# First hand-synchronised five-engine kernel: sparse edge attention over a graph, a normalised adjacency product, and two layer norms

A Trainium2 kernel in raw Bass, reviewed for correctness before it was run.

## The reference

~~~python
import numpy as np
import jax
import jax.numpy as jnp
def _softmax(x, axis=-1):
    return jax.nn.softmax(x, axis=axis)
def _gelu(x):
    return jax.nn.gelu(x, approximate=True)
def _silu(x):
    return jax.nn.silu(x)
def _sigmoid(x):
    return jax.nn.sigmoid(x)
def _layernorm(x, axis=-1, eps=1e-05):
    m = jnp.mean(x, axis=axis, keepdims=True)
    v = jnp.var(x, axis=axis, keepdims=True)
    return (x - m) / jnp.sqrt(v + eps)
def _scatter_add(tgt, idx, src, axis=0):
    return tgt.at[idx].add(src)
def _segment_sum(src, seg, n):
    return jax.ops.segment_sum(src, seg, n)
kernel_name = 'mk_adj_resnorm_d2_adj_r2_372e08'
def setup_inputs(seed: int=0):
    np.random.seed(seed)
    _w = jnp.asarray
    def _rec_inputs():
        import jax
        import jax.numpy as jnp
        _gk = jax.random.key(seed)
        x = -0.0004776 + 1.001 * jax.random.normal(jax.random.fold_in(_gk, 1), (1354, 512), jnp.float32)
        _a = jax.random.bernoulli(jax.random.fold_in(_gk, 2), 0.0118168, (1354, 1354))
        _a = jnp.logical_or(_a, jnp.eye(1354, dtype=bool))
        _af = _a.astype(jnp.float32)
        adj = _af
        return (x, adj)
    x, adj = _rec_inputs()
    def _L0_gnn_setup():
        import jax, jax.numpy as jnp
        import numpy as np
        N, H, E, HEADS = (1500, 512, 10000, 8)
        DK = H // HEADS
        key = jax.random.key(seed)
        k1, k2, k3, k4 = jax.random.split(key, 4)
        inst_feature = jax.random.normal(k1, (N, H), dtype=jnp.float32)
        rel_pair_index = jax.random.randint(k2, (E, 2), 0, N, dtype=jnp.int64)
        agg = jnp.zeros((N, N), dtype=jnp.float32)
        agg = agg.at[rel_pair_index[:, 0], rel_pair_index[:, 1]].set(1.0)
        agg = agg.at[jnp.arange(N), jnp.arange(N)].set(1.0)
        std = float(np.sqrt(2.0 / (H + DK)))
        Wq = jax.random.normal(k3, (H, H), dtype=jnp.float32) * std
        Wk = jax.random.normal(k4, (H, H), dtype=jnp.float32) * std
        bq = jnp.zeros((H,), dtype=jnp.float32)
        bk = jnp.zeros((H,), dtype=jnp.float32)
        return {'inst_feature': inst_feature, 'aggregator_matrix': agg, 'rel_pair_index': rel_pair_index, 'Wq': Wq, 'bq': bq, 'Wk': Wk, 'bk': bk}
    _L0_gnn_all = _L0_gnn_setup()
    _L0_gnn_in = {k: v for k, v in _L0_gnn_all.items() if k in ('rel_pair_index', 'Wq', 'bq', 'Wk', 'bk')}
    del _L0_gnn_all
    def _L1_gnn_setup():
        import jax, jax.numpy as jnp
        import numpy as np
        N = 4096
        D = 512
        def adjacent_mat(adj):
            adj = adj + jnp.eye(adj.shape[0], dtype=adj.dtype)
            deg = jnp.sum(adj, axis=1)
            dinv = jnp.where(deg > 0, deg ** (-0.5), 0.0).astype(adj.dtype)
            return dinv[:, None] * adj * dinv[None, :]
        key = jax.random.key(seed)
        k1, k2 = jax.random.split(key)
        x = jax.random.normal(k1, (N, D), dtype=jnp.float32)
        Coefficient2 = 1e-08 * jnp.ones((N, N), dtype=jnp.float32)
        A = jax.random.uniform(k2, (N, N), dtype=jnp.float32)
        return {'x': x, 'Coefficient2': Coefficient2, 'A': A}
    _L1_gnn_all = _L1_gnn_setup()
    _L1_gnn_in = {k: v for k, v in _L1_gnn_all.items() if k in ()}
    del _L1_gnn_all
    return {'x': x, 'adj': adj, 'L0_gnn_rel_pair_index': _L0_gnn_in['rel_pair_index'], 'L0_gnn_Wq': _L0_gnn_in['Wq'], 'L0_gnn_bq': _L0_gnn_in['bq'], 'L0_gnn_Wk': _L0_gnn_in['Wk'], 'L0_gnn_bk': _L0_gnn_in['bk']}
def reference(x, adj, L0_gnn_rel_pair_index, L0_gnn_Wq, L0_gnn_bq, L0_gnn_Wk, L0_gnn_bk):
    import jax
    import jax.numpy as jnp
    def _L0_gnn_ref(inst_feature, aggregator_matrix, rel_pair_index, Wq, bq, Wk, bk):
        import jax, jax.numpy as jnp
        import numpy as np
        N, H, E, HEADS = (1500, 512, 10000, 8)
        DK = H // HEADS
        n = inst_feature.shape[0]
        sub = rel_pair_index[:, 0]
        obj = rel_pair_index[:, 1]
        q = (inst_feature[sub] @ Wq.T + bq).reshape(-1, HEADS, DK)
        k = (inst_feature[obj] @ Wk.T + bk).reshape(-1, HEADS, DK)
        att = ((q * k).sum(-1) / np.sqrt(DK)).T.astype(inst_feature.dtype)
        scores = jnp.zeros((HEADS, n, n), dtype=inst_feature.dtype)
        scores = scores.at[:, sub, obj].set(att)
        mask = (1.0 - aggregator_matrix).astype(bool)
        scores = jnp.where(mask[None], -jnp.inf, scores)
        di = jnp.arange(n)
        scores = scores.at[:, di, di].set(1e-07)
        attn = jax.nn.softmax(scores, axis=2)
        aggregator_factor = attn.sum(axis=0) / HEADS
        return aggregator_factor @ inst_feature
    def _L1_gnn_ref(x, Coefficient2, A):
        import jax, jax.numpy as jnp
        import numpy as np
        N = 4096
        D = 512
        def adjacent_mat(adj):
            adj = adj + jnp.eye(adj.shape[0], dtype=adj.dtype)
            deg = jnp.sum(adj, axis=1)
            dinv = jnp.where(deg > 0, deg ** (-0.5), 0.0).astype(adj.dtype)
            return dinv[:, None] * adj * dinv[None, :]
        A_c = jax.lax.stop_gradient(A)
        adj = adjacent_mat((A_c + A_c.T) * 0.5)
        y = Coefficient2 @ adj
        y = y @ x
        return y
    x = _layernorm(x + _L0_gnn_ref(x, adj, L0_gnn_rel_pair_index, L0_gnn_Wq, L0_gnn_bq, L0_gnn_Wk, L0_gnn_bk), axis=-1)
    x = _layernorm(x + _L1_gnn_ref(x, adj, adj), axis=-1)
    return x
_drawn_inputs = setup_inputs
def setup_inputs(seed=0):
    import zlib
    import numpy as np
    out = dict(_drawn_inputs(seed))
    spreads = {'L0_gnn_bq': (0.0, 0.8), 'L0_gnn_bk': (0.0, 0.8)}
    factors = {'L0_gnn_Wq': 4.81, 'L0_gnn_Wk': 4.595}
    for name, (base, spread) in spreads.items():
        noise = np.random.default_rng([zlib.crc32(name.encode()), seed]).standard_normal(out[name].shape)
        drawn = base * np.exp(spread * noise) if base else spread * noise
        out[name] = jnp.asarray(drawn.astype(out[name].dtype))
    for name, factor in factors.items():
        out[name] = (out[name] * factor).astype(out[name].dtype)
    return out
~~~

## The kernel

A first version; none has passed the check yet.

The kernel avoids the dense per-head score matrices. It keeps only the pairs that the adjacency admits, packs them into tiles of 128 slots, and computes their scores, row maxima and softmax weights. The zero-score entries are covered by a split-precision product of the adjacency with x. The second layer runs as two products, with A + Aᵀ + 2I and then with A, on hi/lo fp16 terms. Every engine runs its own program in a raw block, ordered only by explicit semaphores, with loops whose trip count is read from the data.

~~~python
import concourse.bass as bass
from concourse import mybir
from concourse.alu_op_type import AluOpType as ALU
from contextlib import ExitStack
ACT = mybir.ActivationFunctionType
AX = mybir.AxisListType
f32, bf16, f16, i32 = mybir.dt.float32, mybir.dt.bfloat16, mybir.dt.float16, mybir.dt.int32
P = 128
N, H = 1354, 512
HEADS = 8
DK = H // HEADS
E = 10000
C = -(-N // P)
NP = C * P
TAIL = N - (C - 1) * P
EC = -(-E // P)
EFULL = E // EC
EREST = E - EFULL * EC
HC = H // P
STAGES = 3
DIAG = 1e-7
EPS = 1e-5
FAR = 1e30
XS, ZS = 2048.0, 64.0
GROUP_A = list(range(0, 6))
GROUP_B = list(range(6, C))
PIECES = [(0, 4), (4, 8), (8, C)]
class Steps:
    def __init__(self, eng, sem, base=0):
        self.eng, self.sem, self.base, self.n = eng, sem, base, 0
    def __call__(self, instruction):
        instruction.then_inc(self.sem, 1)
        self.n += 1
        self.eng.wait_ge(self.sem, self.base + self.n)
LOOP1_STEPS, LOOP2_STEPS, LOOP3_STEPS = 23, 10, 5
def build(nc, x, adj_t, pairs, wq_t, bq, wk_t, bk, out):
    ctx = ExitStack()
    with ctx:
        ctx.enter_context(nc.allow_non_contiguous_dma(reason="the adjacency's diagonal"))
        def sb(name, shape, dt):
            return ctx.enter_context(nc.sbuf_tensor(name, shape, dt))
        def sem(name):
            return ctx.enter_context(nc.semaphore(name))
        at = sb("at", [P, C, NP], f16)
        bm = sb("bm", [P, C, NP], f16)
        xs = sb("xs", [P, C, H], f32)
        h = sb("h", [P, C, H], f32)
        parts = sb("parts", [P, 3 * C * H], bf16)
        stage = sb("stage", [P, STAGES * NP], f32)
        gath = sb("gath", [P, 2, H], f32)
        gath_t = sb("gath_t", [P, 2, HC, P], f32)
        biases = sb("biases", [1, 2, H], f32)
        xp = parts[:, :].rearrange("p (s c d) -> p s c d", s=3, c=C)
        words = parts[:, :].bitcast(f32)
        onehot = parts[:, 0:EC * P].bitcast(f16).rearrange("p (c s) -> p c s", s=P)
        w0 = EC * P // 2
        rows_e = words[:, w0:w0 + NP]
        rows_t = words[:, w0 + NP:w0 + 2 * NP].rearrange("p (c s) -> p c s", c=C)
        diag = words[:, 0:9 * P].rearrange("p (h s) -> p h s", h=9)
        far = words[:, 1152:1152 + 1024].rearrange("p (h s) -> p h s", h=HEADS)
        prod = words[:, 2176:2176 + H]
        k_sb = words[:, 2688:2688 + H]
        xt = parts[:, 0:2 * C * H].bitcast(f16).rearrange("p (s c d) -> p s c d", s=2, c=C)
        zt = xs[:, :, :].bitcast(f16).rearrange("p c d -> p (c d)").rearrange("p (s c d) -> p s c d", s=2, c=C)
        stg = stage[:, :].rearrange("p (s n) -> p s n", s=STAGES)
        w_sb = stage[:, 0:2 * HC * H].rearrange("p (w c n) -> p w c n", w=2, c=HC)
        ident = sb("ident", [P, P], f32)
        ident16 = sb("ident16", [P, P], f16)
        ones = sb("ones", [P, P], f32)
        ones16 = sb("ones16", [P, P], f16)
        before = sb("before", [P, P], f32)
        above16 = sb("above16", [P, P], f16)
        node_row = sb("node_row", [P, NP], f16)
        slot_row = sb("slot_row", [P, P], f16)
        node_id = sb("node_id", [P, C], f32)
        slot_id = sb("slot_id", [P, EC], f32)
        spare = sb("spare", [P, 2], f32)
        raw = sb("raw", [P, EC, 2], i32)
        pf = sb("pf", [P, EC, 2], f32)
        pg = sb("pg", [P, EC, 2], f32)
        ok = sb("ok", [P, EC], f32)
        ok2 = sb("ok2", [P, EC], f32)
        at_idx = sb("at_idx", [P, EC], i32)
        kept = sb("kept", [P, EC], f32)
        code = sb("code", [P, EC, 3], f16)
        rank = sb("rank", [P, EC], f32)
        rank16 = sb("rank16", [P, EC], f16)
        onecol = sb("onecol", [P, EC], f32)
        total16 = sb("total16", [P, 1], f16)
        base = sb("base", [P, 2], f32)
        count_i = sb("count_i", [P, 2], i32)
        tiles_i = sb("tiles_i", [P, 1], i32)
        slots = sb("slots", [P, EC, 4], f32)
        own_idx = sb("own_idx", [P, EC], i32)
        scores = sb("scores", [P, EC, HEADS], f32)
        weights = sb("weights", [P, EC, 9], f32)
        so = sb("so", [P, 4], f32)
        so_i = sb("so_i", [P, 2], i32)
        slot_f = sb("slot_f", [P, 1], f32)
        idx_i = sb("idx_i", [P, 1], i32)
        tmp = sb("tmp", [P, 4], f32)
        same = sb("same", [P, P], f32)
        same2 = sb("same2", [P, P], f32)
        s8 = sb("s8", [P, 9], f32)
        r8 = sb("r8", [P, 9], f32)
        owner = sb("owner", [P, 1], f32)
        m_tab = sb("m_tab", [P, C, HEADS], f32)
        z_tab = sb("z_tab", [P, C, 9], f32)
        q_tab = sb("q_tab", [P, C, 9], f32)
        e_diag = sb("e_diag", [P, C, HEADS], f32)
        e_zero = sb("e_zero", [P, C, HEADS], f32)
        zz = sb("zz", [P, C, HEADS], f32)
        c_tab = sb("c_tab", [P, C], f32)
        d_tab = sb("d_tab", [P, C], f32)
        a_ii = sb("a_ii", [P, C], f32)
        row3 = sb("row3", [P, C, 3], f32)
        row_a = sb("row_a", [P, C], f32)
        deg = sb("deg", [P, C], f32)
        dinv = sb("dinv", [P, C], f32)
        dinv_x = sb("dinv_x", [P, C], f32)
        dinv_z = sb("dinv_z", [P, C], f32)
        stats = sb("stats", [P, C, 6], f32)
        mv = sb("mv", [P, C, 2], f32)
        std = sb("std", [P, C], f32)
        rstd = sb("rstd", [P, C], f32)
        nmr = sb("nmr", [P, C], f32)
        eps_c = sb("eps_c", [P, 1], f32)
        ps = ctx.enter_context(nc.psum_tensor("ps", [P, 8, 512], f32))
        owners = nc.dram_tensor("owners", [N * N + P, 1], f32).ap()
        pads = sem("pads")
        pairs_in = sem("pairs_in")
        x_in = sem("x_in")
        aii_in = sem("aii_in")
        bias_in = sem("bias_in")
        w_in = sem("w_in")
        stage_in = [sem(f"stage_in{i}") for i in range(STAGES)]
        at_ready = sem("at_ready")
        consts = sem("consts")
        pool_step = sem("pool_step")
        pool_passed = sem("pool_passed")
        idx_ready = sem("idx_ready")
        kept_in = sem("kept_in")
        x_first = sem("x_first")
        x_rest = sem("x_rest")
        x_second = sem("x_second")
        x_third = sem("x_third")
        ax_done = sem("ax_done")
        ax_out = sem("ax_out")
        a_piece = sem("a_piece")
        a_out = sem("a_out")
        bm_ready = sem("bm_ready")
        deg_ready = sem("deg_ready")
        root_ready = sem("root_ready")
        v_step = sem("v_step")
        base_in = sem("base_in")
        base_done = sem("base_done")
        tiles_ready = sem("tiles_ready")
        l1_step = sem("l1_step")
        l1_onehot = sem("l1_onehot")
        l1_packed = sem("l1_packed")
        l1_idx = sem("l1_idx")
        l1_own = sem("l1_own")
        l1_sub = sem("l1_sub")
        l1_obj = sem("l1_obj")
        l1_turned = sem("l1_turned")
        l1_turned_sb = sem("l1_turned_sb")
        l1_k = sem("l1_k")
        l1_q = sem("l1_q")
        l1_k_sb = sem("l1_k_sb")
        l1_subdiag = sem("l1_subdiag")
        l1_subrow = sem("l1_subrow")
        l1_sdiag = sem("l1_sdiag")
        l1_srow = sem("l1_srow")
        l1_max = sem("l1_max")
        l1_table = sem("l1_table")
        l1_tile = sem("l1_tile")
        l2_step = sem("l2_step")
        l2_own = sem("l2_own")
        l2_diag = sem("l2_diag")
        l2_row = sem("l2_row")
        l2_rows_t = sem("l2_rows_t")
        l2_m = sem("l2_m")
        l2_arg = sem("l2_arg")
        l2_exp = sem("l2_exp")
        l2_weights = sem("l2_weights")
        l2_table = sem("l2_table")
        l2_tile = sem("l2_tile")
        exp_arg = sem("exp_arg")
        exp_done = sem("exp_done")
        cax_in = sem("cax_in")
        cax_done = sem("cax_done")
        q_ready = sem("q_ready")
        l3_step = sem("l3_step")
        l3_obj = sem("l3_obj")
        l3_diag = sem("l3_diag")
        l3_row = sem("l3_row")
        l3_rows_t = sem("l3_rows_t")
        l3_q = sem("l3_q")
        l3_v = sem("l3_v")
        l3_done = sem("l3_done")
        l3_added = sem("l3_added")
        l3_tile = sem("l3_tile")
        var0 = sem("var0")
        std0 = sem("std0")
        x1_ready = sem("x1_ready")
        xt_hi = sem("xt_hi")
        xt_lo = sem("xt_lo")
        bx_done = sem("bx_done")
        zt_hi = sem("zt_hi")
        zt_lo = sem("zt_lo")
        y_done = sem("y_done")
        y_added = sem("y_added")
        var1 = sem("var1")
        std1 = sem("std1")
        scaled = sem("scaled")
        out_done = sem("out_done")
        x_rows = x[0:(C - 1) * P, :].rearrange("(c p) d -> p c d", p=P)
        adj_flat = adj_t.rearrange("a b -> (a b)").rearrange("(n o) -> n o", o=1)
        def loop_tiles(eng):
            eng.wait_ge(tiles_ready, 1)
            return eng.value_load(tiles_i[0:1, 0:1], min_val=1, max_val=EC)
        block = ctx.enter_context(nc.Block())
        @block.sync
        def _(sp):
            sp.wait_ge(pads, 1)
            sp.dma_start(raw[0:EFULL, :, :], pairs[0:EFULL * EC, :].rearrange("(p c) two -> p c two", c=EC)).then_inc(pairs_in, 16)
            sp.dma_start(raw[EFULL:EFULL + 1, 0:EREST, :],
                         pairs[EFULL * EC:E, :].rearrange("(p c) two -> p c two", p=1)).then_inc(pairs_in, 16)
            sp.wait_ge(pads, 4)
            sp.dma_start(xs[:, 0:C - 1, :], x_rows).then_inc(x_in, 16)
            sp.dma_start(xs[0:TAIL, C - 1, :], x[(C - 1) * P:N, :]).then_inc(x_in, 16)
            for k in range(C):
                if k >= STAGES:
                    sp.wait_ge(at_ready, k - STAGES + 1)
                rows = P if k < C - 1 else TAIL
                sp.dma_start(stg[0:rows, k % STAGES, 0:N], adj_t[k * P:k * P + rows, :]).then_inc(stage_in[k % STAGES], 16)
            sp.dma_start(a_ii[:, 0:C - 1].rearrange("p (c o) -> p c o", o=1), bass.AP(tensor=adj_t.tensor, offset=0, ap=[[N + 1, P], [P * (N + 1), C - 1], [1, 1]])).then_inc(aii_in, 16)
            sp.dma_start(a_ii[0:TAIL, C - 1:C],
                         bass.AP(tensor=adj_t.tensor, offset=(C - 1) * P * (N + 1), ap=[[N + 1, TAIL], [1, 1]])).then_inc(aii_in, 16)
            sp.dma_start(biases[0:1, 0, :], bq.rearrange("(o n) -> o n", o=1)).then_inc(bias_in, 16)
            sp.dma_start(biases[0:1, 1, :], bk.rearrange("(o n) -> o n", o=1)).then_inc(bias_in, 16)
            sp.wait_ge(at_ready, C)
            sp.dma_start(w_sb[:, 0, :, :], wq_t.rearrange("(c p) n -> p c n", p=P)).then_inc(w_in, 16)
            sp.dma_start(w_sb[:, 1, :, :], wk_t.rearrange("(c p) n -> p c n", p=P)).then_inc(w_in, 16)
            for i in range(C):
                rows = P if i < C - 1 else TAIL
                sp.wait_ge(scaled, i + 1)
                sp.dma_start(out[i * P:i * P + rows, :], h[0:rows, i, :]).then_inc(out_done, 16)
            sp.wait_ge(out_done, 16 * C)
        @block.gpsimd
        def _(pool):
            step = Steps(pool, pool_step)
            for t in (ident, ident16, before, above16):
                v = 0.0 if t in (ident, ident16) else 1.0
                pool.memset(t[:, :], v).then_inc(pool_step, 1)
                step.n += 1
            pool.wait_ge(pool_step, step.n)
            for t in (ident, ident16):
                pool.affine_select(out=t[:, :], in_=t[:, :], compare_op=ALU.not_equal, fill=1.0, base=0,
                                   pattern=[[-1, P]], channel_multiplier=1).then_inc(consts, 1)
            pool.affine_select(out=before[:, :], in_=before[:, :], compare_op=ALU.is_gt, fill=0.0, base=0,
                               pattern=[[-1, P]], channel_multiplier=1).then_inc(consts, 1)
            pool.affine_select(out=above16[:, :], in_=above16[:, :], compare_op=ALU.is_gt, fill=0.0, base=0,
                               pattern=[[1, P]], channel_multiplier=-1).then_inc(consts, 1)
            imp = dict(allow_small_or_imprecise_dtypes=True)
            pool.iota(slot_row[:, :], pattern=[[1, P]], base=1, channel_multiplier=0, **imp).then_inc(consts, 1)
            pool.iota(node_id[:, :], pattern=[[P, C]], base=0, channel_multiplier=1, **imp).then_inc(consts, 1)
            pool.iota(slot_id[:, :], pattern=[[P, EC]], base=0, channel_multiplier=1, **imp).then_inc(consts, 1)
            pool.iota(spare[:, 0:1], pattern=[[0, 1]], base=N * N, channel_multiplier=1, **imp).then_inc(consts, 1)
            pool.iota(spare[:, 1:2], pattern=[[0, 1]], base=-N * N, channel_multiplier=-1, **imp).then_inc(consts, 1)
            pool.iota(node_row[:, :], pattern=[[1, NP]], base=0, channel_multiplier=0, **imp).then_inc(consts, 1)
            pool.wait_ge(idx_ready, 1)
            for c in range(EC):
                pool.indirect_dma_start(out=kept[:, c:c + 1], out_offset=None, in_=adj_flat,
                                        in_offset=bass.IndirectOffsetOnAxis(ap=at_idx[:, c:c + 1], axis=0)).then_inc(kept_in, 16)
            def pool_wait(signal, value):
                pool.wait_ge(signal, value)
                pool.sem_inc(pool_passed, 1)
            tiles = loop_tiles(pool)
            with pool.Fori(0, tiles) as t:
                pool_wait(l1_idx, t + 1)
                pool.indirect_dma_start(out=gath[:, 0, :], out_offset=None, in_=x,
                                        in_offset=bass.IndirectOffsetOnAxis(ap=so_i[:, 0:1], axis=0)).then_inc(l1_sub, 16)
                pool.indirect_dma_start(out=gath[:, 1, :], out_offset=None, in_=x,
                                        in_offset=bass.IndirectOffsetOnAxis(ap=so_i[:, 1:2], axis=0)).then_inc(l1_obj, 16)
                pool.indirect_dma_start(out=owners, out_offset=bass.IndirectOffsetOnAxis(ap=idx_i[:, 0:1], axis=0),
                                        in_=slot_f[:, 0:1], in_offset=None).then_inc(l1_own, 16)
                pool_wait(l1_tile, t + 1)
            pool_wait(l1_own, tiles * 16)
            with pool.Fori(0, tiles) as t:
                pool_wait(l2_row, t + 1)
                pool.indirect_dma_start(out=owner[:, 0:1], out_offset=None, in_=owners,
                                        in_offset=bass.IndirectOffsetOnAxis(ap=idx_i[:, 0:1], axis=0)).then_inc(l2_own, 16)
                pool_wait(l2_tile, t + 1)
            with pool.Fori(0, tiles) as t:
                pool_wait(l3_diag, t + 1)
                pool.indirect_dma_start(out=gath[:, 1, :], out_offset=None, in_=x,
                                        in_offset=bass.IndirectOffsetOnAxis(ap=so_i[:, 1:2], axis=0)).then_inc(l3_obj, 16)
                pool_wait(l3_tile, t + 1)
        @block.scalar
        def _(act):
            act.wait_ge(x_in, 32)
            for k in range(C):
                act.activation(xp[:, 0, k, :], xs[:, k, :], ACT.Copy).then_inc(x_first, 1)
                act.wait_ge(x_rest, k + 1)
                act.activation(xp[:, 1, k, :], h[:, k, :], ACT.Copy).then_inc(x_second, 1)
                act.wait_ge(stage_in[k % STAGES], 16 * (k // STAGES + 1))
                rows = P if k < C - 1 else TAIL
                if k == C - 1:
                    act.wait_ge(pads, 7)
                act.activation(at[0:rows, k, 0:N], stg[0:rows, k % STAGES, 0:N], ACT.Copy).then_inc(at_ready, 1)
            def ax_evacuate(n, i, bank):
                act.wait_ge(ax_done, n + 1)
                if n == 0:
                    act.wait_ge(x_third, C)
                act.activation(h[:, i, :], ps[:, bank, :], ACT.Copy).then_inc(ax_out, 1)
            for n, i in enumerate(GROUP_A):
                ax_evacuate(n, i, i)
            for r in range(C):
                for n, (lo, hi) in enumerate(PIECES):
                    q = 3 * r + n
                    act.wait_ge(a_piece, q + 1)
                    act.activation(bm[:, r, lo * P:hi * P], ps[:, 6 + q % 2, 0:(hi - lo) * P], ACT.Copy,
                                   accum_out=row3[:, r, n:n + 1]).then_inc(a_out, 1)
            for n, i in enumerate(GROUP_B):
                ax_evacuate(len(GROUP_A) + n, i, n)
            act.wait_ge(deg_ready, 1)
            act.activation(std[:, :], deg[:, :], ACT.Sqrt).then_inc(root_ready, 1)
            tiles = loop_tiles(act)
            with act.Fori(0, tiles) as t:
                for w in range(2):
                    act.wait_ge(l1_turned, 2 * t + w + 1)
                    act.activation(gath_t[:, w, :, :], ps[:, 3 + w, :].rearrange("p (c s) -> p c s", c=HC), ACT.Copy).then_inc(l1_turned_sb, 1)
                act.wait_ge(l1_k, t + 1)
                act.activation(k_sb, ps[:, 6, :], ACT.Copy).then_inc(l1_k_sb, 1)
                act.wait_ge(l1_tile, t + 1)
            with act.Fori(0, tiles) as t:
                act.wait_ge(l2_arg, t + 1)
                act.activation(s8[:, 0:HEADS], s8[:, 0:HEADS], ACT.Exp).then_inc(l2_exp, 1)
            act.wait_ge(exp_arg, 1)
            act.activation(e_diag[:, :, :], e_diag[:, :, :], ACT.Exp).then_inc(exp_done, 1)
            act.activation(e_zero[:, :, :], m_tab[:, :, :], ACT.Exp, scale=-1.0).then_inc(exp_done, 1)
            act.wait_ge(cax_in, 1)
            for i in range(C):
                act.activation(h[:, i, :], h[:, i, :], ACT.Copy, scale=c_tab[:, i:i + 1]).then_inc(cax_done, 1)
            act.wait_ge(var0, 1)
            act.activation(std[:, :], mv[:, :, 1], ACT.Sqrt, bias=eps_c[:, 0:1]).then_inc(std0, 1)
            for i in range(C):
                act.wait_ge(x1_ready, i + 1)
                act.activation(xt[:, 0, i, :], h[:, i, :], ACT.Copy, scale=dinv_x[:, i:i + 1]).then_inc(xt_hi, 1)
            for n, i in enumerate(GROUP_A + GROUP_B):
                act.wait_ge(bx_done, n + 1)
                act.activation(zt[:, 0, i, :], ps[:, n % 8, :], ACT.Copy, scale=dinv_z[:, i:i + 1]).then_inc(zt_hi, 1)
            for i in range(C):
                act.wait_ge(var1, i + 1)
                act.activation(std[:, i:i + 1], mv[:, i, 1:2], ACT.Sqrt, bias=eps_c[:, 0:1]).then_inc(std1, 1)
        @block.tensor
        def _(pe):
            def product(group, banks, bank_free, ready, weights_of, terms, done, extra=None):
                def k_step(k, first, last):
                    ready(k)
                    for n, i in enumerate(group):
                        if first:
                            bank_free(n)
                        for s in range(len(terms)):
                            m = pe.matmul(ps[:, banks[n], :], weights_of(k, i), terms[s][:, k, :],
                                          start=first and s == 0, stop=last and s == len(terms) - 1)
                        if last:
                            m.then_inc(done, 1)
                    if extra:
                        extra(k)
                k_step(0, True, False)
                with pe.Fori(1, C - 1) as k:
                    k_step(k, False, False)
                k_step(C - 1, False, True)
            x_terms = [xp[:, s, :, :] for s in range(3)]
            def a_block(k, i):
                return at[:, k, i * P:(i + 1) * P]
            def x_and_a(k):
                pe.wait_ge(x_second, k + 1)
                pe.wait_ge(x_third, k + 1)
                pe.wait_ge(at_ready, k + 1)
            pe.wait_ge(pads, 7)
            pe.wait_ge(consts, 10)
            product(GROUP_A, GROUP_A, lambda n: None, x_and_a, a_block, x_terms, ax_done)
            for r in range(C):
                for n, (lo, hi) in enumerate(PIECES):
                    q = 3 * r + n
                    if q >= 2:
                        pe.wait_ge(a_out, q - 1)
                    for j in range(lo, hi):
                        m = pe.matmul(ps[:, 6 + q % 2, (j - lo) * P:(j - lo + 1) * P],
                                      at[:, j, r * P:(r + 1) * P], ident16[:, :], start=True, stop=True)
                    m.then_inc(a_piece, 1)
            product(GROUP_B, list(range(len(GROUP_B))), lambda n: pe.wait_ge(ax_out, n + 1), lambda k: None,
                    a_block, x_terms, ax_done)
            pe.wait_ge(base_in, 1)
            pe.matmul(ps[:, 5, 0:1], above16[:, :], total16[:, :], start=True, stop=True)
            pe.matmul(ps[:, 5, 1:2], ones16[:, :], total16[:, :], start=True, stop=True).then_inc(base_done, 1)
            tiles = loop_tiles(pe)
            with pe.Fori(0, tiles) as t:
                pe.wait_ge(l1_onehot, t + 1)
                for c in range(EC):
                    m = pe.matmul(ps[:, 2, 0:3], onehot[:, c, :], code[:, c, :], start=(c == 0), stop=(c == EC - 1))
                m.then_inc(l1_packed, 1)
                pe.wait_ge(l1_subdiag, t + 1)
                pe.matmul(ps[:, 7, 0:P], ones[:, :], diag[:, 8, :], start=True, stop=True).then_inc(l1_subrow, 1)
                for w, got in enumerate((l1_sub, l1_obj)):
                    pe.wait_ge(got, 16 * t + 16)
                    for c in range(HC):
                        m = pe.transpose(ps[:, 3 + w, c * P:(c + 1) * P], gath[:, w, c * P:(c + 1) * P], ident[:, :])
                    m.then_inc(l1_turned, 1)
                pe.wait_ge(w_in, 32)
                pe.wait_ge(bias_in, 32)
                for w, done in ((1, l1_k), (0, l1_q)):
                    pe.wait_ge(l1_turned_sb, 2 * t + 2)
                    for c in range(HC):
                        pe.matmul(ps[:, 5 + w, :], gath_t[:, w, c, :], w_sb[:, w, c, :], start=(c == 0), stop=False)
                    pe.matmul(ps[:, 5 + w, :], ones[0:1, :], biases[0:1, w, :], start=False, stop=True).then_inc(done, 1)
                pe.wait_ge(l1_sdiag, t + 1)
                for g in range(2):
                    m = pe.matmul(ps[:, 3 + g, :], ones[:, :], words[:, g * 512:(g + 1) * 512], start=True, stop=True)
                m.then_inc(l1_srow, 1)
                pe.wait_ge(l1_max, t + 1)
                for c in range(C):
                    m = pe.matmul(ps[:, 2, 16 + HEADS * c:16 + HEADS * (c + 1)], rows_e[:, c * P:(c + 1) * P], r8[:, 0:HEADS], start=True, stop=True)
                m.then_inc(l1_table, 1)
                pe.wait_ge(l1_tile, t + 1)
            with pe.Fori(0, tiles) as t:
                pe.wait_ge(l2_diag, t + 1)
                pe.matmul(ps[:, 7, 0:P], ones[:, :], diag[:, 8, :], start=True, stop=True).then_inc(l2_row, 1)
                pe.wait_ge(l2_rows_t, t + 1)
                for c in range(C):
                    m = pe.matmul(ps[:, 5, 0:HEADS], rows_t[:, c, :], m_tab[:, c, :], start=(c == 0), stop=(c == C - 1))
                m.then_inc(l2_m, 1)
                pe.wait_ge(l2_weights, t + 1)
                for c in range(C):
                    m = pe.matmul(ps[:, 6, 9 * c:9 * (c + 1)], rows_e[:, c * P:(c + 1) * P], r8[:, :], start=True, stop=True)
                m.then_inc(l2_table, 1)
                pe.wait_ge(l2_tile, t + 1)
            with pe.Fori(0, tiles) as t:
                pe.wait_ge(l3_diag, t + 1)
                pe.matmul(ps[:, 7, 0:P], ones[:, :], diag[:, 8, :], start=True, stop=True).then_inc(l3_row, 1)
                pe.wait_ge(l3_rows_t, t + 1)
                for c in range(C):
                    m = pe.matmul(ps[:, 6, 0:9], rows_t[:, c, :], q_tab[:, c, :], start=(c == 0), stop=(c == C - 1))
                m.then_inc(l3_q, 1)
                pe.wait_ge(l3_v, t + 1)
                for c in range(C):
                    if c >= 6:
                        pe.wait_ge(l3_added, C * t + c - 5)
                    pe.matmul(ps[:, c % 6, :], rows_e[:, c * P:(c + 1) * P], prod, start=True, stop=True).then_inc(l3_done, 1)
                pe.wait_ge(l3_tile, t + 1)
            x1_terms = [xt[:, s, :, :] for s in range(2)]
            z_terms = [zt[:, s, :, :] for s in range(2)]
            def b_block(k, i):
                return bm[:, k, i * P:(i + 1) * P]
            pe.wait_ge(bm_ready, 1)
            order = GROUP_A + GROUP_B
            product(GROUP_A, GROUP_A, lambda n: None,
                    lambda k: pe.wait_ge(xt_lo, k + 1), b_block, x1_terms, bx_done)
            product(GROUP_B, [n % 8 for n in GROUP_B], lambda n: pe.wait_ge(zt_lo, n - 1) if n >= 2 else None,
                    lambda k: None, b_block, x1_terms, bx_done)
            product(GROUP_A, [(n + C) % 8 for n in GROUP_A],
                    lambda n: pe.wait_ge(zt_lo, n + C - 8 + 1),
                    lambda k: pe.wait_ge(zt_lo, k + 1), a_block, z_terms, y_done)
            product(GROUP_B, [(n + C) % 8 for n in GROUP_B],
                    lambda n: pe.wait_ge(y_added, n + len(GROUP_A) - 8 + 1) if n + len(GROUP_A) >= 8 else pe.wait_ge(zt_lo, C),
                    lambda k: None, a_block, z_terms, y_done)
        @block.vector
        def _(dve):
            main = Steps(dve, v_step)
            dve.memset(raw[:, :, :], N).then_inc(pads, 1)
            dve.memset(xs[:, C - 1, :], 0.0).then_inc(pads, 1)
            dve.memset(a_ii[:, :], 0.0).then_inc(pads, 1)
            dve.memset(eps_c[:, :], EPS).then_inc(pads, 1)
            dve.memset(at[:, C - 1, :], 0.0).then_inc(pads, 1)
            dve.memset(at[:, 0:C - 1, N:NP], 0.0).then_inc(pads, 1)
            dve.memset(ones[:, :], 1.0).then_inc(pads, 1)
            main(dve.memset(ones16[:, :], 1.0))
            main(dve.memset(onecol[:, :], 1.0))
            main(dve.memset(m_tab[:, :, :], DIAG))
            main(dve.memset(z_tab[:, :, :], 0.0))
            main(dve.memset(kept[:, :], 0.0))
            dve.wait_ge(pairs_in, 32)
            main(dve.tensor_copy(pf[:, :, :], raw[:, :, :]))
            main(dve.tensor_scalar(pg[:, :, :], pf[:, :, :], 0.0, float(N), ALU.is_lt, ALU.mult))
            main(dve.tensor_tensor(pf[:, :, :], pf[:, :, :], pg[:, :, :], ALU.add))
            main(dve.tensor_scalar(pg[:, :, :], pf[:, :, :], 0.0, None, ALU.is_ge))
            main(dve.scalar_tensor_tensor(pg[:, :, :], pf[:, :, :], float(N), pg[:, :, :], ALU.is_lt, ALU.mult))
            main(dve.tensor_tensor(ok[:, :], pg[:, :, 0], pg[:, :, 1], ALU.mult))
            main(dve.tensor_tensor(ok2[:, :], pf[:, :, 0], pf[:, :, 1], ALU.not_equal))
            main(dve.tensor_tensor(ok[:, :], ok[:, :], ok2[:, :], ALU.mult))
            main(dve.scalar_tensor_tensor(ok2[:, :], pf[:, :, 1], float(N), pf[:, :, 0], ALU.mult, ALU.add))
            dve.tensor_tensor(at_idx[:, :], ok2[:, :], ok[:, :], ALU.mult).then_inc(idx_ready, 1)
            main(dve.tensor_tensor(code[:, :, 0], pf[:, :, 0], ok[:, :], ALU.mult))
            main(dve.tensor_tensor(code[:, :, 1], pf[:, :, 1], ok[:, :], ALU.mult))
            main(dve.tensor_copy(code[:, :, 2], ok[:, :]))
            for k in range(C):
                dve.wait_ge(x_first, k + 1)
                dve.tensor_tensor(h[:, k, :], xs[:, k, :], xp[:, 0, k, :], ALU.subtract).then_inc(x_rest, 1)
                dve.wait_ge(x_rest, k + 1)
                dve.wait_ge(x_second, k + 1)
                dve.tensor_tensor(xp[:, 2, k, :], h[:, k, :], xp[:, 1, k, :], ALU.subtract).then_inc(x_third, 1)
            for r in range(C):
                dve.wait_ge(a_out, 3 * r + 3)
                dve.scalar_tensor_tensor(bm[:, r, :], bm[:, r, :], 1.0, at[:, r, :], ALU.mult, ALU.add,
                                         accum_out=deg[:, r:r + 1]).then_inc(v_step, 1)
                main.n += 1
            dve.wait_ge(v_step, main.n)
            on_diag = [bm[:, c, c * P:(c + 1) * P] for c in range(C)]
            for c in range(C):
                main(dve.scalar_tensor_tensor(on_diag[c], ident16[:, :], 2.0, on_diag[c], ALU.mult, ALU.add))
            dve.tensor_reduce(row_a[:, :], row3[:, :, :], AX.X, ALU.add).then_inc(bm_ready, 1)
            dve.tensor_scalar(deg[:, :], deg[:, :], 0.5, 1.0, ALU.mult, ALU.add).then_inc(deg_ready, 1)
            dve.wait_ge(root_ready, 1)
            main(dve.reciprocal(dinv[:, :], std[:, :]))
            main(dve.tensor_scalar(dinv_x[:, :], dinv[:, :], XS, None, ALU.mult))
            main(dve.tensor_scalar(dinv_z[:, :], dinv[:, :], 0.5 * ZS / XS, None, ALU.mult))
            dve.wait_ge(kept_in, 16 * EC)
            main(dve.scalar_tensor_tensor(ok[:, :], kept[:, :], 1.0, ok[:, :], ALU.is_equal, ALU.mult))
            main(dve.tensor_tensor_scan(rank[:, :], onecol[:, :], ok[:, :], 0.0, ALU.mult, ALU.add))
            dve.tensor_copy(total16[:, :], rank[:, EC - 1:EC]).then_inc(base_in, 1)
            dve.wait_ge(base_done, 1)
            main(dve.tensor_copy(base[:, :], ps[:, 5, 0:2]))
            main(dve.scalar_tensor_tensor(rank[:, :], rank[:, :], base[:, 0:1], ok[:, :], ALU.add, ALU.mult))
            main(dve.tensor_scalar(count_i[:, 0:1], base[:, 1:2], 1.0, float(P - 1), ALU.max, ALU.add))
            dve.tensor_scalar(tiles_i[:, :], count_i[:, 0:1], 7, None, ALU.logical_shift_right).then_inc(tiles_ready, 1)
            dve.wait_ge(ax_out, C)
            dve.wait_ge(consts, 10)
            tiles = loop_tiles(dve)
            with dve.Fori(0, tiles) as t:
                step = Steps(dve, l1_step, t * LOOP1_STEPS)
                step(dve.tensor_copy(rank16[:, :], rank[:, :]))
                dve.tensor_tensor(onehot, rank16[:, :].rearrange("p (c o) -> p c o", o=1).to_broadcast([P, EC, P]),
                                  slot_row[:, :].rearrange("p (o s) -> p o s", o=1).to_broadcast([P, EC, P]),
                                  ALU.is_equal).then_inc(l1_onehot, 1)
                step(dve.tensor_scalar(rank[:, :], rank[:, :], -float(P), None, ALU.add))
                step(dve.tensor_copy(slot_f[:, :], slot_id[:, bass.ds(t, 1)]))
                dve.wait_ge(l1_packed, t + 1)
                step(dve.tensor_copy(so[:, 0:3], ps[:, 2, 0:3]))
                step(dve.tensor_scalar(tmp[:, 0:1], so[:, 2:3], spare[:, 1:2], spare[:, 0:1], ALU.mult, ALU.add))
                step(dve.scalar_tensor_tensor(tmp[:, 1:2], so[:, 0:1], float(N), so[:, 1:2], ALU.mult, ALU.add))
                step(dve.tensor_tensor(idx_i[:, :], tmp[:, 0:1], tmp[:, 1:2], ALU.add))
                dve.tensor_copy(so_i[:, :], so[:, 0:2]).then_inc(l1_idx, 1)
                step(dve.tensor_scalar(tmp[:, 2:3], so[:, 0:1], so[:, 2:3], None, ALU.add))
                step(dve.tensor_scalar(so[:, 3:4], tmp[:, 2:3], -1.0, None, ALU.add))
                dve.tensor_scalar(diag[:, 8, :], ident[:, :], so[:, 3:4], None, ALU.mult).then_inc(l1_subdiag, 1)
                step(dve.tensor_copy(slots[:, bass.ds(t, 1), :].rearrange("p o f -> p (o f)"), so[:, :]))
                step(dve.tensor_copy(own_idx[:, bass.ds(t, 1)], idx_i[:, :]))
                step(dve.tensor_scalar(rows_e, node_row[:, :], so[:, 3:4], None, ALU.is_equal))
                dve.wait_ge(l1_subrow, t + 1)
                step(dve.tensor_scalar(same[:, :], ps[:, 7, 0:P], so[:, 3:4], None, ALU.is_equal))
                step(dve.tensor_tensor(same2[:, :], same[:, :], before[:, :], ALU.mult))
                step(dve.tensor_reduce(tmp[:, 3:4], same2[:, :], AX.X, ALU.add))
                step(dve.tensor_scalar(tmp[:, 2:3], tmp[:, 3:4], 0.0, None, ALU.is_equal))
                step(dve.tensor_scalar(same[:, :], same[:, :], -1.0, FAR, ALU.add, ALU.mult))
                dve.wait_ge(l1_q, t + 1)
                dve.wait_ge(l1_k_sb, t + 1)
                step(dve.tensor_tensor(prod, ps[:, 5, :], k_sb, ALU.mult))
                step(dve.tensor_reduce(s8[:, 0:HEADS], prod.rearrange("p (h d) -> p h d", h=HEADS), AX.X, ALU.add))
                step(dve.tensor_scalar(s8[:, 0:HEADS], s8[:, 0:HEADS], 1.0 / float(DK) ** 0.5, None, ALU.mult))
                dve.tensor_tensor(diag[:, 0:HEADS, :], ident[:, :].rearrange("p (o s) -> p o s", o=1).to_broadcast([P, HEADS, P]),
                                  s8[:, 0:HEADS].rearrange("p (h o) -> p h o", o=1).to_broadcast([P, HEADS, P]),
                                  ALU.mult).then_inc(l1_sdiag, 1)
                dve.tensor_copy(scores[:, bass.ds(t, 1), :].rearrange("p o f -> p (o f)"), s8[:, 0:HEADS]).then_inc(l1_step, 1)
                step.n += 1
                dve.wait_ge(l1_srow, t + 1)
                step(dve.tensor_tensor(far, ps[:, 3:5, :].rearrange("p b (h s) -> p (b h) s", s=P),
                                       same[:, :].rearrange("p (o s) -> p o s", o=1).to_broadcast([P, HEADS, P]), ALU.add))
                step(dve.tensor_reduce(r8[:, 0:HEADS], far, AX.X, ALU.max))
                dve.tensor_scalar(r8[:, 0:HEADS], r8[:, 0:HEADS], tmp[:, 2:3], None, ALU.mult).then_inc(l1_max, 1)
                dve.wait_ge(l1_own, 16 * t + 16)
                dve.wait_ge(l1_table, t + 1)
                dve.tensor_tensor(m_tab[:, :, :], m_tab[:, :, :],
                                  ps[:, 2, 16:16 + HEADS * C].rearrange("p (c h) -> p c h", c=C), ALU.max).then_inc(l1_tile, 1)
                assert step.n == LOOP1_STEPS, step.n
                dve.wait_ge(l1_tile, t + 1)
            with dve.Fori(0, tiles) as t:
                step = Steps(dve, l2_step, t * LOOP2_STEPS)
                step(dve.tensor_copy(so[:, :], slots[:, bass.ds(t, 1), :].rearrange("p o f -> p (o f)")))
                step(dve.tensor_copy(idx_i[:, :], own_idx[:, bass.ds(t, 1)]))
                dve.tensor_scalar(diag[:, 8, :], ident[:, :], so[:, 3:4], None, ALU.mult).then_inc(l2_diag, 1)
                step(dve.tensor_scalar(rows_e, node_row[:, :], so[:, 3:4], None, ALU.is_equal))
                step(dve.tensor_copy(slot_f[:, :], slot_id[:, bass.ds(t, 1)]))
                step(dve.tensor_copy(s8[:, 0:HEADS], scores[:, bass.ds(t, 1), :].rearrange("p o f -> p (o f)")))
                dve.wait_ge(l2_row, t + 1)
                dve.tensor_tensor(rows_t, ps[:, 7, 0:P].rearrange("p (o s) -> p o s", o=1).to_broadcast([P, C, P]),
                                  node_id[:, :].rearrange("p (c o) -> p c o", o=1).to_broadcast([P, C, P]),
                                  ALU.is_equal).then_inc(l2_rows_t, 1)
                dve.wait_ge(l2_m, t + 1)
                step(dve.tensor_tensor(s8[:, 0:HEADS], s8[:, 0:HEADS], ps[:, 5, 0:HEADS], ALU.subtract))
                dve.tensor_scalar(s8[:, 0:HEADS], s8[:, 0:HEADS], so[:, 2:3], None, ALU.mult).then_inc(l2_arg, 1)
                dve.wait_ge(l2_own, 16 * t + 16)
                step(dve.tensor_tensor(tmp[:, 0:1], owner[:, :], slot_f[:, :], ALU.is_equal))
                step(dve.tensor_tensor(tmp[:, 0:1], tmp[:, 0:1], so[:, 2:3], ALU.mult))
                dve.wait_ge(l2_exp, t + 1)
                step(dve.tensor_scalar(r8[:, 0:HEADS], s8[:, 0:HEADS], tmp[:, 0:1], None, ALU.mult))
                dve.tensor_copy(r8[:, 8:9], tmp[:, 0:1]).then_inc(l2_weights, 1)
                dve.wait_ge(l2_weights, t + 1)
                step(dve.tensor_copy(weights[:, bass.ds(t, 1), :].rearrange("p o f -> p (o f)"), r8[:, :]))
                dve.wait_ge(l2_table, t + 1)
                dve.tensor_tensor(z_tab[:, :, :], z_tab[:, :, :],
                                  ps[:, 6, 0:9 * C].rearrange("p (c h) -> p c h", c=C), ALU.add).then_inc(l2_tile, 1)
                assert step.n == LOOP2_STEPS, step.n
                dve.wait_ge(l2_tile, t + 1)
            dve.tensor_scalar(e_diag[:, :, :], m_tab[:, :, :], -1.0, DIAG, ALU.mult, ALU.add).then_inc(exp_arg, 1)
            dve.wait_ge(aii_in, 32)
            main(dve.tensor_tensor(row_a[:, :], row_a[:, :], a_ii[:, :], ALU.subtract))
            main(dve.tensor_tensor(row_a[:, :], row_a[:, :], z_tab[:, :, 8], ALU.subtract))
            dve.wait_ge(exp_done, 2)
            main(dve.tensor_tensor(zz[:, :, :], e_zero[:, :, :],
                                   row_a[:, :].rearrange("p (c o) -> p c o", o=1).to_broadcast([P, C, HEADS]), ALU.mult))
            main(dve.tensor_tensor(zz[:, :, :], zz[:, :, :], e_diag[:, :, :], ALU.add))
            main(dve.tensor_tensor(zz[:, :, :], zz[:, :, :], z_tab[:, :, 0:HEADS], ALU.add))
            main(dve.reciprocal(zz[:, :, :], zz[:, :, :]))
            main(dve.tensor_scalar(q_tab[:, :, 0:HEADS], zz[:, :, :], 1.0 / HEADS, None, ALU.mult))
            main(dve.tensor_tensor(e_zero[:, :, :], e_zero[:, :, :], q_tab[:, :, 0:HEADS], ALU.mult))
            main(dve.tensor_tensor(e_diag[:, :, :], e_diag[:, :, :], q_tab[:, :, 0:HEADS], ALU.mult))
            main(dve.tensor_reduce(c_tab[:, :], e_zero[:, :, :], AX.X, ALU.add))
            dve.tensor_scalar(q_tab[:, :, 8], c_tab[:, :], -1.0, None, ALU.mult).then_inc(cax_in, 1)
            main(dve.tensor_reduce(d_tab[:, :], e_diag[:, :, :], AX.X, ALU.add))
            main(dve.tensor_tensor(a_ii[:, :], a_ii[:, :], c_tab[:, :], ALU.mult))
            main(dve.scalar_tensor_tensor(d_tab[:, :], d_tab[:, :], 1.0, a_ii[:, :], ALU.add, ALU.subtract))
            for i in range(C):
                dve.wait_ge(cax_done, i + 1)
                dve.scalar_tensor_tensor(h[:, i, :], xs[:, i, :], d_tab[:, i:i + 1], h[:, i, :], ALU.mult, ALU.add).then_inc(v_step, 1)
                main.n += 1
            dve.wait_ge(v_step, main.n)
            with dve.Fori(0, tiles) as t:
                step = Steps(dve, l3_step, t * LOOP3_STEPS)
                step(dve.tensor_copy(so[:, :], slots[:, bass.ds(t, 1), :].rearrange("p o f -> p (o f)")))
                step(dve.tensor_copy(so_i[:, :], so[:, 0:2]))
                dve.tensor_scalar(diag[:, 8, :], ident[:, :], so[:, 3:4], None, ALU.mult).then_inc(l3_diag, 1)
                step(dve.tensor_scalar(rows_e, node_row[:, :], so[:, 3:4], None, ALU.is_equal))
                dve.wait_ge(l3_row, t + 1)
                dve.tensor_tensor(rows_t, ps[:, 7, 0:P].rearrange("p (o s) -> p o s", o=1).to_broadcast([P, C, P]),
                                  node_id[:, :].rearrange("p (c o) -> p c o", o=1).to_broadcast([P, C, P]),
                                  ALU.is_equal).then_inc(l3_rows_t, 1)
                dve.wait_ge(l3_q, t + 1)
                step(dve.tensor_tensor(r8[:, :], ps[:, 6, 0:9], weights[:, bass.ds(t, 1), :].rearrange("p o f -> p (o f)"), ALU.mult))
                step(dve.tensor_reduce(tmp[:, 0:1], r8[:, :], AX.X, ALU.add))
                dve.wait_ge(l3_obj, 16 * t + 16)
                dve.tensor_scalar(prod, gath[:, 1, :], tmp[:, 0:1], None, ALU.mult).then_inc(l3_v, 1)
                for c in range(C):
                    dve.wait_ge(l3_done, C * t + c + 1)
                    dve.tensor_tensor(h[:, c, :], h[:, c, :], ps[:, c % 6, :], ALU.add).then_inc(l3_added, 1)
                dve.wait_ge(l3_added, C * t + C)
                assert step.n == LOOP3_STEPS, step.n
                dve.sem_inc(l3_tile, 1)
            for i in range(C):
                dve.bn_stats(stats[:, i, :], h[:, i, :]).then_inc(v_step, 1)
                main.n += 1
                dve.wait_ge(v_step, main.n)
                dve.bn_aggr(mv[:, i, :], stats[:, i, :]).then_inc(v_step, 1)
                main.n += 1
            dve.wait_ge(v_step, main.n)
            dve.sem_inc(var0, 1)
            dve.wait_ge(std0, 1)
            main(dve.reciprocal(rstd[:, :], std[:, :]))
            for i in range(C):
                dve.tensor_scalar(h[:, i, :], h[:, i, :], mv[:, i, 0:1], rstd[:, i:i + 1], ALU.subtract, ALU.mult).then_inc(x1_ready, 1)
                dve.wait_ge(x1_ready, i + 1)
                dve.wait_ge(xt_hi, i + 1)
                dve.scalar_tensor_tensor(xt[:, 1, i, :], h[:, i, :], dinv_x[:, i:i + 1], xt[:, 0, i, :],
                                         ALU.mult, ALU.subtract).then_inc(xt_lo, 1)
            for n, i in enumerate(GROUP_A + GROUP_B):
                dve.wait_ge(zt_hi, n + 1)
                dve.scalar_tensor_tensor(zt[:, 1, i, :], ps[:, n % 8, :], dinv_z[:, i:i + 1], zt[:, 0, i, :],
                                         ALU.mult, ALU.subtract).then_inc(zt_lo, 1)
            for n, i in enumerate(GROUP_A + GROUP_B):
                dve.wait_ge(y_done, n + 1)
                dve.scalar_tensor_tensor(h[:, i, :], ps[:, (n + C) % 8, :], 1.0 / ZS, h[:, i, :],
                                         ALU.mult, ALU.add).then_inc(y_added, 1)
                dve.wait_ge(y_added, n + 1)
                main(dve.bn_stats(stats[:, i, :], h[:, i, :]))
                dve.bn_aggr(mv[:, i, :], stats[:, i, :]).then_inc(var1, 1)
                dve.wait_ge(std1, n + 1)
                main(dve.reciprocal(rstd[:, i:i + 1], std[:, i:i + 1]))
                dve.tensor_scalar(h[:, i, :], h[:, i, :], mv[:, i, 0:1], rstd[:, i:i + 1],
                                  ALU.subtract, ALU.mult).then_inc(scaled, 1)
def kernel(x, adj, L0_gnn_rel_pair_index, L0_gnn_Wq, L0_gnn_bq, L0_gnn_Wk, L0_gnn_bk):
    import numpy as np
    import concourse.bacc as bacc
    from concourse.bass_utils import run_bass_kernel_spmd
    laid_out = {
        "x": np.ascontiguousarray(x),
        "adj_t": np.ascontiguousarray(np.asarray(adj).T),
        "pairs": np.ascontiguousarray(L0_gnn_rel_pair_index),
        "wq_t": np.ascontiguousarray(np.asarray(L0_gnn_Wq).T),
        "bq": np.ascontiguousarray(L0_gnn_bq),
        "wk_t": np.ascontiguousarray(np.asarray(L0_gnn_Wk).T),
        "bk": np.ascontiguousarray(L0_gnn_bk),
    }
    nc = bacc.Bacc("TRN2", target_bir_lowering=False, num_devices=1)
    args = [nc.dram_tensor(f"in_{k}", a.shape, mybir.dt.from_np(a.dtype), kind="ExternalInput").ap() for k, a in laid_out.items()]
    out = nc.dram_tensor("out", (N, H), f32, kind="ExternalOutput").ap()
    build(nc, *args, out)
    r = run_bass_kernel_spmd(nc, [{f"in_{k}": a for k, a in laid_out.items()}], core_ids=[0])
    return r.results[0]["out"]
~~~

## The check

The check is the build for the chip, then a run in the instruction-level simulator with its race detector on. The run must end, and the outputs must be finite and agree with the reference within bounds. The ways it can end:

A. it passes
B. a data race: two accesses to the same memory (SBUF, PSUM or DRAM) that nothing orders, a PSUM bank conflict among them
C. a semaphore race: a wait that different increments can meet, or an increment or clear that is not ordered with a wait and can change what the wait sees
D. deadlock or hang: instructions wait on each other for ever, whether the build finds the cycle, the simulator stops, or the run times out
E. NaN or inf turns up in an output or on the way
F. wrong values: finite, but they differ from the reference by more than the check allows
G. a read of memory that was never written or still holds another tile's data, or an access out of bounds
H. the build refuses the kernel: no space, an operand or instruction that the hardware rules do not allow, or a check of the builder such as low-precision accumulation
I. the chip stops the program with an error

## The review, before the run

**Space and aliases.** The large buffers take about 170 KB per partition and the small ones about 21 KB, which fits. `parts` holds 8448 words. `onehot` covers 0–5056, `rows_e` 5056–6464 and `rows_t` 6464–7872. `diag`, `far`, `prod` and `k_sb` lie inside the `onehot` range.
- DVE first writes `onehot` after `dve.wait_ge(ax_out, C)`, so PE has finished reading `xp`.
- `diag[:, 8, :]` is written after `l1_packed`. ACT writes `k_sb` after `l1_k`, which PE raises after its packing matmuls.
- `xt` is written after `l3_added`, so `rows_e` and `prod` are dead. `zt` replaces `xs` after its last read into `h`.
- `w_sb` replaces `stage` after `at_ready` reaches 11.

**PSUM banks.**
- Transposed pieces alternate banks 6 and 7. Piece q waits for `a_out` ≥ q−1, which is the evacuation of piece q−2.
- The second product's group B uses banks 6, 7, 0, 1, 2. Bank 0 waits for `zt_lo` ≥ 1.
- The last product uses 3, 4, 5, 6, 7, 0, waiting for `zt_lo` ≥ n+4, then 1 to 5. Bank 3 waits for `y_added` ≥ 1, and banks 1 and 2 wait for all 11 `zt_lo`.
- ACT and DVE both read bank n%8, but `zt_hi` puts ACT first. ACT cannot get eight ahead, because PE refills the bank only after `zt_lo`.
- In loop 3, c=6 reuses bank 0 after `l3_added` ≥ 11t+1.
- Packed `start=True` matmuls in one bank are harmless. By the Trainium skill's PSUM page a start clears bits, not data, and no accumulation group there is left open.

**Counts.** The three DVE loops make 23, 10 and 5 steps, matching the constants. `consts` gets 10, `pads` 7 and `kept_in` 79·16. Each `stage_in` semaphore has one DMA in flight. Shared DMA semaphores such as `pairs_in`, `x_in` and `w_in` are awaited only at their totals.

**Same-engine hazards.** Dependent DVE pairs mostly go through `main`, `step` or an explicit wait. The others close through another engine:
- `row_a` through `deg_ready`/`root_ready`.
- The zeroed columns of `at`, and `ident16`, through PE's waits on `pads` and `consts`, then `a_piece` and `a_out`.

**DMA reuse.** `so_i`, `idx_i`, `slot_f` and `gath` are rewritten only after `l1_own`, `l2_own`, `l3_obj` or the tile semaphore. Loop 2 reads `owners` after `pool_wait(l1_own, tiles * 16)`. Empty slots point to N²+p, inside N²+128, and are written before they are read.

**Indices and numerics.** About 10000·0.815·0.0118 ≈ 96 pairs survive, so one trip is likely. Indices near 1.83 million are exact in fp32, and node ids up to 1407 are exact in fp16. Out-of-range and self pairs get rank 0, and duplicate pairs in different tiles are resolved by `owner`. The row maximum starts at 1e-7, matching the diagonal. The denominator contains a term near one, so it cannot vanish. Padded rows stay zero and their variance is guarded by `EPS`. Scaled fp16 values reach a few thousand at most. The degree is taken before 2I is added, which is correct.

**Deadlock.** SP, ACT, PE, DVE and Pool were followed in order through the split, the pieces, the root and the loops. No wait cycle was found.

**Least trust.** The place is `product`, where PE indexes both matmul operands and its waits with a loop register (`at[:, k, …]`, `terms[s][:, k, :]`), with fp16 weights against bf16 moving data. A builder restriction would show there. Next is the byte-disjoint pair `dve.memset(at[:, 0:C - 1, N:NP], 0.0)` and ACT's writes to `at[…, 0:N]`, which is ordered through `x_rest`.

Chances: A 0.51, B 0.13, C 0.04, D 0.04, E 0.02, F 0.06, G 0.05, H 0.13, I 0.02.

Forecast: A

## The result

The version passed the check.

## Why

The result shows that the build accepted the kernel, the run ended and the outputs agreed. No earlier version or ablation is shown, so the reasons below come from reading the code.

**Eight PSUM banks, many users.** The transposed pieces alternate banks 6 and 7. `pe.wait_ge(a_out, q - 1)` holds piece q until ACT has copied out piece q−2. One less would let PE write a bank that ACT still reads.

The last product has the same shape. Its group B starts at bank 1, and its n=2 reuses bank 3, first filled by n=0 of group A. `pe.wait_ge(y_added, n + len(GROUP_A) - 8 + 1)` gives 1 there. Without the `+ 1` it gives 0 and orders nothing.

ACT and DVE both read bank `n % 8`, but `dve.wait_ge(zt_hi, n + 1)` makes DVE second.

**Bank 5 before the packing.** PE's group B waits only for `ax_out` up to 5, while the evacuation of bank 5 is the sixth. `pe.wait_ge(base_in, 1)` covers it. DVE raises `base_in` after `root_ready`, and ACT raises that after all eleven `ax_evacuate` calls in its program.

**One storage, several lives.** `parts` holds the bf16 terms of x, then `onehot`, `diag` and `rows_e`, then `xt`. DVE enters the loops after `dve.wait_ge(ax_out, C)`, so PE has finished with `xp`. It writes `diag[:, 8, :]` over `onehot` after `l1_packed`. A write ahead of that wait would race with PE's packing matmuls.

**Same-engine order.** Most dependent DVE pairs go through `Steps`, which adds `self.eng.wait_ge(self.sem, self.base + self.n)`. The trip base `t * LOOP1_STEPS` is right only if the constant is exact. The bodies count to 23, 10 and 5, and the asserts check them. A base too high would stop DVE, and one too low would make waits pass early on later trips.

**Increments without an instruction.** `dve.sem_inc(l3_tile, 1)` follows `dve.wait_ge(l3_added, C * t + C)`, and `dve.sem_inc(var0, 1)` follows a wait on `v_step`. Both therefore signal completed work. PE waits on the first before a new trip, in which it rewrites banks 0 to 5 with no `l3_added` wait for c below 6. That trip's `l3_diag`, which DVE issues after the same `l3_added` wait, gives PE the same order.

**DMA counts.** `l1_sub`, `l1_obj` and `l1_own` are separate and have one transfer each in flight. `kept_in` has 79 transfers and is awaited only at `16 * EC`.

**Duplicates and empty slots.** A repeated pair has the same score every time, so for copies in different tiles it does not matter which writer stays in `owners`. The owner test counts it once. An empty slot writes and reads its own place N²+p, so nothing unwritten is read.

**Numbers.** x is split into three bf16 terms, and the second layer uses fp16 high and low terms scaled by `XS` and `ZS`. Indices near N² = 1833316 are below 2^24. The degree is accumulated before 2I is added, and `dinv_z` carries the factor 0.5.

**Not settled.** About 96 surviving pairs are expected from the input densities, which gives one trip. The trip count is not printed, so the reuse from trip to trip was probably not run. The numerical margin is not shown. The pass also does not say how finely the race detector compares the byte-disjoint writes to `at`.

## On a chip

The Trainium skill's VectorE page says that a dependent instruction on the same engine can read stale data without a semaphore, so on a chip the explicit waits carry the correctness. Its PSUM page puts collisions at bank and quadrant level, with a hardware error raised; no collision was found by reading, but no chip run is shown. The accuracy of the chip's `Exp` and `Sqrt` tables against this check's bounds is also open.

## The review in hindsight

The forecast was right. What decided it was following order through other engines instead of stopping at a missing direct wait. `row_a` was closed through `deg_ready`/`root_ready`, and `ident16` through PE's wait on `consts`, then `a_piece` and `a_out`. The bank table for the last two products, worked with real numbers, covered the bank reuse there.

The place named for least trust, loop-register operands in `product` with fp16 weights against bf16 data, was accepted by the builder. Nothing shown spoke against it, and 0.13 on H was a fair price for an unknown rule.

One gap is real. The review estimated "one trip is likely" but did not add that a pass would then say little about trip-to-trip reuse, although it argued safety over all trips. It also did not name the bank 5 reuse before the packing, which no direct `ax_out` wait covers and which `base_in` makes safe.

## What to carry to other kernels

In a hand-synchronised kernel, a missing direct wait is not yet a race: follow the chain through the other engines to an instruction's own completion increment before calling it one. Work bank reuse out as a table of bank, previous user and awaited count, because a count one too low can leave the reuse unordered. Before trusting a bare semaphore increment, check that a wait that covers the work, or an explicit drain, stands before it. Where the trip count comes from the data, estimate it, since a pass may have run a single trip.
